# A change to a kernel

A Trainium2 kernel in raw Bass. Each change is traced through the code before it is run; then its result is given, and at the end why.

## The inputs

From the reference program:

~~~python
kernel_name = 'mk_prb_d1_jaxref_r8_eb7d6d'
~~~

The reference program's inputs, by name, type and shape:

~~~text
L0_attn_x: float32 [4, 1024, 128]
L0_attn_norm_g: float32 [128]
L0_attn_norm_b: float32 [128]
L0_attn_qw: float32 [128, 128]
L0_attn_kw: float32 [128, 128]
L0_attn_vw: float32 [128, 128]
L0_attn_ow: float32 [128, 128]
L0_attn_ob: float32 [128]
L0_attn_ffn_norm_g: float32 [128]
L0_attn_ffn_norm_b: float32 [128]
L0_attn_w1: float32 [256, 128]
L0_attn_b1: float32 [256]
L0_attn_w2: float32 [128, 256]
L0_attn_b2: float32 [128]
L0_ffn_wqkv: float32 [2, 128, 1536]
L0_ffn_q_scale: float32 [2, 64]
L0_ffn_k_scale: float32 [2, 64]
L0_ffn_wo: float32 [2, 512, 128]
L0_ffn_ln_g: float32 [2, 128]
L0_ffn_ln_b: float32 [2, 128]
L0_ffn_w1: float32 [2, 128, 682]
L0_ffn_b1: float32 [2, 682]
L0_ffn_w2: float32 [2, 341, 128]
L0_ffn_b2: float32 [2, 128]
~~~

## The kernel

This version passes the check below. Parts that the changes do not touch are left out, as marked.

~~~python
from contextlib import ExitStack
import concourse.bass as bass
import numpy as np
from concourse import mybir
F32 = mybir.dt.float32
BF16 = mybir.dt.bfloat16
ALU = mybir.AluOpType
ACT = mybir.ActivationFunctionType
AX = mybir.AxisListType
P = 128
NB = 4
T = 1024
NT = T // P
D = 128
RH, RD = 16, 8
BL = 32
NBL = P // BL
NG = 4
DEPTH = 2
H, DH = 8, 64
INNER = H * DH
WIN = 64
HID = int(D * 4 * 2 / 3)
CHUNKS = [(0, 128), (128, 128), (256, HID - 256)]
NC = len(CHUNKS)
EPS = 1e-5
MASKED = -1e30
C_ID, C_GRP, C_GQ, C_GK, C_BD, C_VM, C_CAUSAL = 0, 128, 256, 384, 512, 640, 768
C_HM = C_CAUSAL + BL
C_GM, C_SD = C_HM + NG, C_HM + 2 * NG
C_END = C_SD + 1
MASK_END = 3 * P + WIN
# ... lines 33 to 66 left out
    before = (i[:WIN, None] <= i[None, :WIN])
# ... lines 68 to 74 left out
def need(eng, sem, value):
    if isinstance(value, int) and value <= 0:
        return
    eng.wait_ge(sem, value)
def program(nc, a, out):
    with ExitStack() as ctx:
        def sb(name, shape, dt=F32):
            return ctx.enter_context(nc.sbuf_tensor(name, shape, dt))
        def sem(name):
            return ctx.enter_context(nc.semaphore(name))
        cst = sb("cst", [P, C_END])
        ident = cst[:, C_ID:C_ID + P]
# ... lines 87 to 93 left out
        group_mask = cst[:, C_GM:C_GM + NG]
# ... lines 95 to 110 left out
        COLS = {"ng": 0, "nb": 1, "ob": 2, "fg": 3, "fb": 4, "b1a": 5, "b2a": 7,
                "lg": 8, "lb": 10, "b2": 12}
        def c(name, k=0):
            return col[:, COLS[name] + k:COLS[name] + k + 1]
# ... lines 115 to 144 left out
        pr = sb("pr", [P, 2, H, P])
        prT = sb("prT", [P, H, P])
        rec = sb("rec", [P, 2, 4])
        o = sb("o", [P, INNER])
        oT = sb("oT", [P, 4, P])
        xr = sb("xr", [P, NB, 1 + P])
        lmv = sb("lmv", [P, NB, 2])
        lbst = sb("lbst", [P, NB, 6])
        lvar = sb("lvar", [P, NB])
        lrs = sb("lrs", [P, NB])
        hn = sb("hn", [P, NB, D])
        hs = hn
        hnT = sb("hnT", [P, NB * P])
        gg = sb("gg", [P, 2, NB * P])
        hf = hidden[:, :].rearrange("p (k n) -> p k n", k=NC)
        xa = sb("xa", [P, NB, P])
        asq = sb("asq", [P, P])
        ass = sb("ass", [P, 2, 2])
        ars = sb("ars", [P, 2, 2])
        aqk = sb("aqk", [P, 2, 2, P])
        avm = sb("avm", [P, 2, NBL, P])
        aqkT = sb("aqkT", [P, 2, 2, P])
        araw = pr[:, :, :, :].rearrange("p u h n -> p (u h) n")[:, 0:8, :]
        state = sb("state", [P, NB, BL])
        vx = m2[:, 0, :].rearrange("p (u c n) -> p u c n", u=2, c=NBL)
        kx = sq[:, :].rearrange("p (u c j n) -> p u c j n", u=2, c=NBL, j=NG)
        qx = prT[:, :, :].rearrange("p h n -> p (h n)").rearrange("p (u c g n) -> p u c g n", u=2, c=NBL, g=NG)
        sm = m1[:, 0, :].rearrange("p (u c g n) -> p u c g n", u=2, c=NBL, g=NG)
        before = sb("before", [P, NB, NBL, BL])
        ayT = gg[:, 0, :]
        att = before[:, :, :, :].rearrange("p b c n -> p b (c n)")
        afh = avm[:, :, :, :].rearrange("p u c n -> p u (c n)")
        value_weights = aT[:, 2, :].rearrange("p (g h d) -> p g h d", g=NG, h=NG)
        fin = aqk[:, :, :, :].rearrange("p u g n -> p (u g) n")
        xs = sb("xs", [P, NB, D])
        osb = aqkT[:, :, :, :].rearrange("p u g n -> p (u g) n")
        pQK = ctx.enter_context(nc.psum_tensor("pQK", [P, 1024], F32))
        pV = ctx.enter_context(nc.psum_tensor("pV", [P, 512], F32))
        pT = ctx.enter_context(nc.psum_tensor("pT", [P, 1024], F32))
        pS = ctx.enter_context(nc.psum_tensor("pS", [P, 1024], F32))
        pM = ctx.enter_context(nc.psum_tensor("pM", [P, 512], F32))
        ffn_banks = (pT, pS, pT)
        xn_banks = (pM, pV)
        qkv_banks = (pV[:, :], pT[:, 512:1024])
        pY = pS[:, 512:1024]
        def score_bank(b):
            return pQK[:, 512 * (b % 2):512 * (b % 2) + 512]
        x_ld = [sem(f"x_ld{b}") for b in range(NB)]
        cst_ld, tab_ld, aw_ld, wqkv_ld, w1_ld, w_ld, gain_ld, col_ld = (
            sem(n) for n in ("cst_ld", "tab_ld", "aw_ld", "wqkv_ld", "w1_ld", "w_ld", "gain_ld", "col_ld"))
        memset_done, mask_done = sem("memset_done"), sem("mask_done")
        xst_done, st_done, var_done, rstd_done, xn_done, xnt_mm, xnt_ev, cs_done = (
            sem(n) for n in ("xst_done", "st_done", "var_done", "rstd_done", "xn_done", "xnt_mm", "xnt_ev", "cs_done"))
        awt_mm, awt_ev, be_mm, be_done, w1g_done, rope_done = (
            sem(n) for n in ("awt_mm", "awt_ev", "be_mm", "be_done", "w1g_done", "rope_done"))
        gn = [{n: sem(f"gn{k}_{n}") for n in ("agg", "dve", "mm", "var", "rs", "done")} for k in range(2)]
        LS = {n: sem(n) for n in (
            "carried", "v_kept", "h_ready", "qk_mm", "v_mm", "sq_done", "ss_done", "mul_done", "max_ss", "rn_done", "add_done",
            "qkn_done", "t_mm", "t_ev", "v_ev", "s_mm", "mx_done", "sub_done", "exp_done",
            "pt_mm", "pt_ev", "o_mm", "rec_done", "o_done", "ot_mm", "ot_ev", "wo_mm", "xr_carried", "xr_done", "hs",
            "ln_mm", "ln_bst", "ln_st", "ln_eps", "ln_rs", "hn_done", "hnt_mm", "hnt_ev", "ag_mm", "gelu_done",
            "hf_done", "w2_mm", "x2_done")}
        A = {n: sem(f"a_{n}") for n in (
            "xa", "qkv_mm", "sqq", "v", "floor", "rs", "qk", "t_mm", "t_ev", "vx_mm", "vx", "kx", "qx", "st_mm", "sm",
            "kv_mm", "kvm", "y_mm", "yt", "faded", "state", "ow_mm", "x1", "cs")}
        G = {n: sem(f"g_{n}") for n in ("xa", "w1_mm", "silu", "w2_mm", "att", "fin", "fin_mm", "xs", "osb", "out")}
        x_steps = a["L0_attn_x"].rearrange("b (t p) d -> t p b d", p=P)
        out_steps = out.rearrange("b (t p) d -> t p b d", p=P)
        block = ctx.enter_context(nc.Block())
        def need_apart(eng, sem, value):
            if isinstance(value, int):
                return need(eng, sem, value)
            register = eng.to_reg(value)
            eng.wait_ge(cst_ld, 32)
            eng.wait_ge(sem, register)
        def counted(eng, value):
            return value if isinstance(value, int) else eng.to_reg(value)
        def is_second_norm(new, k):
            return new and new[0] == 1 and isinstance(new[1], int) and (new[1], k) == (0, 3)
        def step_count(step):
            return NT * step[0] + step[1]
        def count(step, b):
            return NB * step_count(step) + b
        def is_first(step):
            return isinstance(step[1], int) and step[1] == 0
        def is_start(step):
            return step[0] == 0 and is_first(step)
        def at(new, old, k):
            step = new if k >= 0 else old
            return (step, k % NB, count(step, k % NB)) if step else None
        def run_bodies(eng, body):
            body((0, 0), None, None)
            body((0, 1), (0, 0), None)
            with eng.Fori(2, NT) as t:
                body((0, t), (0, t - 1), (0, t - 2))
            body((1, 0), (0, NT - 1), (0, NT - 2))
            body((1, 1), (1, 0), (0, NT - 1))
            with eng.Fori(2, NT) as t:
                body((1, t), (1, t - 1), (1, t - 2))
            body(None, (1, NT - 1), (1, NT - 2))
            body(None, None, (1, NT - 1))
        @block.sync
        def _(sp):
# ... lines 248 to 258 left out
            sp.dma_start(xs[:, :, :], x_steps[0]).then_inc(G["xs"], 16)
            sp.wait_ge(G["osb"], 1)
            sp.dma_start(out_steps[0], osb[:, :, :]).then_inc(G["out"], 16)
            with sp.Fori(1, NT) as t:
                sp.wait_ge(G["out"], 16 * t)
                sp.dma_start(xs[:, :, :], x_steps[t]).then_inc(G["xs"], 16)
                sp.wait_ge(G["osb"], t + 1)
                sp.dma_start(out_steps[t], osb[:, :, :]).then_inc(G["out"], 16)
            sp.wait_ge(G["out"], 16 * NT)
        def pool_slot(eng, new, old, k):
            S = LS
# ... lines 270 to 281 left out
            if new:
                n = count(new, k)
                pool_norm(eng, n, k)
                pool_add(eng, n, k)
                pool_scale(eng, n, k)
        def pool_norm(eng, n, k):
            S = LS
            need_apart(eng, S["ss_done"], n + 1)
            eng.tensor_scalar(rn[:, k % 2, :], ss[:, k % 2, :], 1e-24, None, ALU.max).then_inc(S["max_ss"], 1)
            eng.wait_ge(S["max_ss"], n + 1)
            eng.tensor_tensor(rn[:, k % 2, :], rn[:, k % 2, :], half_neg[:, 0:2 * H], ALU.pow).then_inc(S["rn_done"], 1)
        def pool_ln(eng, step):
            S, ct = LS, step_count(step)
            need_apart(eng, S["ln_st"], NB * ct + NB)
            eng.tensor_scalar(lvar[:, :], lmv[:, :, 1], EPS, None, ALU.add).then_inc(S["ln_eps"], 1)
            eng.wait_ge(S["ln_eps"], ct + 1)
            eng.tensor_tensor(lrs[:, :], lvar[:, :], half_neg[:, 0:NB], ALU.pow).then_inc(S["ln_rs"], 1)
        def pool_add(eng, n, k):
            S = LS
            eng.wait_ge(S["mul_done"], 2 * n + 2)
            eng.tensor_tensor(m1[:, k % 2, :], m1[:, k % 2, :], m2[:, k % 2, :], ALU.add).then_inc(S["add_done"], 1)
        def pool_scale(eng, n, k):
            S = LS
            eng.wait_ge(S["add_done"], n + 1)
            eng.wait_ge(S["rn_done"], n + 1)
            need(eng, S["t_mm"], 2 * (n - 1))
            eng.tensor_tensor(qkn[:, k % 2, :].rearrange("p (h d) -> p h d", d=DH),
                              m1[:, k % 2, :].rearrange("p (h d) -> p h d", d=DH),
                              rn[:, k % 2, :].unsqueeze(2).broadcast_to([P, 2 * H, DH]),
                              ALU.mult).then_inc(S["qkn_done"], 1)
        def pool_retention_norm(eng, t, b):
            n = 4 * t + b
            need_apart(eng, A["sqq"], 2 * n + 2)
            eng.tensor_scalar(ars[:, b % 2, :], ass[:, b % 2, :], 1e-24, None, ALU.max).then_inc(A["floor"], 1)
            eng.wait_ge(A["floor"], n + 1)
            eng.tensor_tensor(ars[:, b % 2, :], ars[:, b % 2, :], half_neg[:, 0:2], ALU.pow).then_inc(A["rs"], 1)
        def pool_retention(eng, t, old):
            last = NB - 1
            n = count((0, t), last)
            eng.wait_ge(LS["ss_done"], n + 1)
            for b in range(NB):
                pool_mask_qk(eng, t, b)
                if b == 0:
                    pool_retention_norm(eng, t, 1)
                if b + 2 < NB:
                    pool_retention_norm(eng, t, b + 2)
            if old:
                pool_ln(eng, old)
            pool_norm(eng, n, last)
            pool_add(eng, n, last)
            pool_scale(eng, n, last)
            pool_state(eng, t)
        def pool_state(eng, t):
            eng.wait_ge(A["y_mm"], 4 * t + 4)
            eng.tensor_tensor(state[:, :, :], state[:, :, :], state_decay.unsqueeze(2).broadcast_to([P, NB, BL]),
                              ALU.mult).then_inc(A["faded"], 1)
            eng.wait_ge(A["faded"], t + 1)
            eng.tensor_tensor(state[:, :, :], state[:, :, :], before[:, :, NBL - 1, :], ALU.add).then_inc(A["state"], 1)
        def pool_mask_qk(eng, t, b):
            n = 4 * t + b
            shape = [P, NBL, NG, BL]
            eng.wait_ge(A["t_ev"], n + 1)
            need(eng, A["st_mm"], n - 1)
            eng.tensor_tensor(kx[:, b % 2, :, :, :],
                              aqkT[:, b % 2, 1, :].rearrange("p (c n) -> p c n", c=NBL).unsqueeze(2).broadcast_to(shape),
                              place_mask.unsqueeze(1).unsqueeze(3).broadcast_to(shape), ALU.mult).then_inc(A["kx"], 1)
            need(eng, A["y_mm"], n - 1)
            eng.tensor_tensor(qx[:, b % 2, :, :, :],
                              aqkT[:, b % 2, 0, :].rearrange("p (c n) -> p c n", c=NBL).unsqueeze(2).broadcast_to(shape),
                              group_mask.unsqueeze(1).unsqueeze(3).broadcast_to(shape), ALU.mult).then_inc(A["qx"], 1)
        def pool_group_norm(eng, k):
            g = gn[k]
            eng.wait_ge(g["var"], 1)
            eng.tensor_tensor(grs[:, :], gtmp[:, 0, :], half_neg[:, 0:NB], ALU.pow).then_inc(g["rs"], 1)
        @block.gpsimd
        def _(eng):
            eng.memset(half_neg[:, :], -0.5).then_inc(memset_done, 1)
            eng.memset(state[:, :, :], 0.0).then_inc(memset_done, 1)
            eng.memset(avm[:, :, :, :], 0.0).then_inc(memset_done, 1)
            eng.memset(xnT[:, :, 0:1], 0.0).then_inc(memset_done, 1)
            eng.memset(x2T[:, :, 0:1], 0.0).then_inc(memset_done, 1)
            for b in range(NB):
                eng.memset(kT[b][:, :, P:P + WIN], 0.0).then_inc(memset_done, 1)
                eng.memset(vmix[b][:, :, 0:DH], 0.0).then_inc(memset_done, 1)
                eng.memset(vown[b][:, :, DH:DH + 1], 1.0).then_inc(memset_done, 1)
                eng.memset(vmix[b][:, :, DH:DH + 1], 1.0).then_inc(memset_done, 1)
            eng.memset(xr[:, :, 0:1], 0.0).then_inc(memset_done, 1)
            eng.wait_ge(memset_done, 6 + 4 * NB)
            for half in range(2):
                steps = slice(half * NT // 2, (half + 1) * NT // 2)
                eng.wait_ge(st_done, NB * steps.stop)
# ... lines 373 to 379 left out
            for l in range(DEPTH):
                for g in range(2):
                    eng.tensor_tensor(rope[l][:, :, g, :], tab[:, :, g, :],
                                      gain[:, l, g, :].unsqueeze(1).broadcast_to([P, NT, DH]),
                                      ALU.mult).then_inc(rope_done, 1)
                    for s in range(2):
                        eng.tensor_tensor(rope[l][:, :, 2 + g, 32 * s:32 * s + 32], tab[:, :, 2 + g, 32 * s:32 * s + 32],
                                          gain[:, l, g, 32 - 32 * s:64 - 32 * s].unsqueeze(1).broadcast_to([P, NT, 32]),
                                          ALU.mult).then_inc(rope_done, 1)
            def body(new, old, ff):
                for k in range(NB):
                    if k == 1 and new and is_start(new):
                        pool_group_norm(eng, 0)
                    if is_second_norm(new, k):
                        pool_group_norm(eng, 1)
                    pool_slot(eng, new, old, k)
                if new and new[0] == 0:
                    pool_retention(eng, new[1], old)
            run_bodies(eng, body)
        def act_load_table(eng, function):
            place = (ACT.Gelu, ACT.Silu, ACT.Exp).index(function)
            eng.activation(warm[:, place:place + 1], half_neg[:, 0:1], function)
        def act_shift(eng, step, b):
            src = xnT if step[0] == 0 else x2T
            need(eng, LS["qk_mm"], count(step, b) - 3)
            for rows, back in ((slice(0, 64), 0), (slice(64, P), 1)):
                eng.activation(hT[rows, b, :], src[rows, b, bass.ds(step[1] * P + 1 - back, P)],
                               ACT.Copy).then_inc(LS["h_ready"], 1)
        def act_slot(eng, new, old, ff, k):
            S = LS
# ... lines 410 to 420 left out
            if turned:
                step, b, m = turned
                eng.wait_ge(S["t_mm"], 2 * m + 1)
                if not is_start(step):
                    eng.wait_ge(S["carried"], m - 3)
                eng.activation(kT[b][:, :, 0:P], pT[:, 512:1024].rearrange("p (c n) -> p c n", c=4), ACT.Copy).then_inc(S["t_ev"], 1)
                eng.wait_ge(S["t_mm"], 2 * m + 2)
                eng.activation(qT[:, :, :], pT[:, 0:512].rearrange("p (c n) -> p c n", c=4), ACT.Copy).then_inc(S["t_ev"], 1)
            if new:
                if not is_start(new):
                    need(eng, S["o_mm"], n - 3)
                    eng.activation(vmix[k][64:P, :, 0:DH], vown[k][64:P, :, 0:DH], ACT.Copy).then_inc(S["v_kept"], 1)
                    eng.activation(kT[k][:, :, P:P + WIN], kT[k][:, :, WIN:P], ACT.Copy).then_inc(S["carried"], 1)
                if k < NB - 1:
                    act_shift(eng, new, k + 1)
# ... lines 436 to 438 left out
                values = pV[:, :].rearrange("p (h d) -> p h d", h=H)
                eng.activation(vown[k][:, :, 0:DH], values, ACT.Copy).then_inc(S["v_ev"], 1)
                eng.activation(vmix[k][0:64, :, 0:DH], values[0:64], ACT.Copy).then_inc(S["v_ev"], 1)
            if ff and ff[0] == 1 and k == 1:
                act_block_ffn(eng, ff[1])
                act_load_table(eng, ACT.Exp)
            weighted = at(new, old, k - 3)
            if weighted:
                eng.wait_ge(S["pt_mm"], weighted[2] + 1)
                eng.activation(prT[:, :, :], pT[:, :].rearrange("p (h n) -> p h n", h=H), ACT.Copy).then_inc(S["pt_ev"], 1)
            if k > 0:
                act_output(eng, old, k)
            if ff and k == 0:
                eng.wait_ge(S["hnt_mm"], step_count(ff) + 1)
                eng.activation(hnT[:, :], pM[:, :], ACT.Copy).then_inc(S["hnt_ev"], 1)
            if k == NB - 1 and new and new[0] == 0:
                act_retention_project(eng, new[1], 0)
# ... lines 456 to 476 left out
        def act_retention_in(eng, t):
            need_apart(eng, A["vx_mm"], 4 * t)
            for b in range(NB):
                eng.activation(xa[:, b, :], xnT[:, b, bass.ds(t * P + 1, P)], ACT.Identity, bias=gsh[0][:, b:b + 1],
                               scale=gsc[0][:, b:b + 1]).then_inc(A["xa"], 1)
        def act_shift_residual(eng, step):
            S = LS
            eng.wait_ge(S["xr_done"], count(step, NB - 1) + 1)
            need(eng, S["hnt_mm"], step_count(step))
            eng.activation(hs[0:64, :, :], xr[0:64, :, 1:1 + P], ACT.Copy).then_inc(S["hs"], 1)
            eng.activation(hs[64:P, :, :], xr[64:P, :, 0:P], ACT.Copy).then_inc(S["hs"], 1)
        def act_exp(eng, b, n):
            eng.wait_ge(LS["sub_done"], n + 1)
            eng.activation(pr[:, b % 2, :, :], pr[:, b % 2, :, :], ACT.Exp).then_inc(LS["exp_done"], 1)
        def act_output(eng, step, b):
            if step:
                eng.wait_ge(LS["ot_mm"], count(step, b) + 1)
                bank = pV if b == 0 else pM
                eng.activation(oT[:, :, :], bank[:, :].rearrange("p (c n) -> p c n", c=4), ACT.Copy).then_inc(LS["ot_ev"], 1)
        def act_gelu(eng, step, k):
            S, l, ct, m = LS, step[0], step_count(step), CHUNKS[k][1]
            eng.wait_ge(S["ag_mm"], NC * ct + k + 1)
            if k >= 2:
                eng.wait_ge(S["hf_done"], NC * ct + k - 1)
            eng.activation(gg[0:m, k % 2, :], ffn_banks[k][0:m, 512:1024], ACT.Gelu,
                           bias=b1e[0:m, l, 1, k:k + 1]).then_inc(S["gelu_done"], 1)
        def act_retention_project(eng, t, b):
            n = 4 * t + b
            bank = qkv_banks[b % 2]
            eng.wait_ge(A["qkv_mm"], n + 1)
            need(eng, A["rs"], n - 1)
            for g in range(2):
                need(eng, A["sqq"], 2 * n + g)
                eng.activation(asq[:, :], bank[:, g * P:(g + 1) * P], ACT.Square,
                               accum_out=ass[:, b % 2, g:g + 1]).then_inc(A["sqq"], 1)
            need(eng, A["kv_mm"], n - 1)
            for c_ in range(NBL):
                rows = slice(0, (c_ + 1) * BL)
                copied = eng.activation(avm[rows, b % 2, c_, :], bank[rows, 2 * P:3 * P], ACT.Copy)
            copied.then_inc(A["v"], 1)
        def act_retention(eng, t, old):
            for k in range(NB):
                n = 4 * t + k
                eng.wait_ge(A["t_mm"], n + 1)
                need(eng, A["qx"], n - 1)
                eng.activation(aqkT[:, k % 2, :, :], pM[:, 0:256].rearrange("p (g n) -> p g n", g=2),
                               ACT.Copy).then_inc(A["t_ev"], 1)
                if k == 0:
                    act_retention_project(eng, t, 1)
                    act_exp(eng, 1, count((0, t), 1))
                    if old:
                        act_shift_residual(eng, old)
                if k + 2 < NB:
                    act_retention_project(eng, t, k + 2)
            eng.wait_ge(A["y_mm"], 4 * t + 4)
            eng.activation(ayT, pY, ACT.Copy).then_inc(A["yt"], 1)
        def act_block_ffn(eng, t):
            for j in range(2):
                eng.wait_ge(G["w1_mm"], 2 * t + j + 1)
                eng.activation(afh[:, j, :], pQK[:, j * 512:(j + 1) * 512], ACT.Silu, bias=c("b1a", j)).then_inc(G["silu"], 1)
        @block.scalar
        def _(eng):
            eng.dma_start(cst[:, :], a["k_cst"]).then_inc(cst_ld, 16)
            eng.dma_start(mask32, a["k_mask"]).then_inc(cst_ld, 16)
            for k, n in enumerate(("qw", "kw", "vw", "ow")):
                eng.dma_start(araw[:, k, :], a["L0_attn_" + n]).then_inc(aw_ld, 16)
            eng.dma_start(araw[:, 4:6, :], a["L0_attn_w1"].rearrange("(c p) d -> p c d", p=P)).then_inc(aw_ld, 16)
            eng.dma_start(araw[:, 6:8, :], a["L0_attn_w2"].rearrange("p (c d) -> p c d", c=2)).then_inc(aw_ld, 16)
            def column(name, ap, k=1):
                with nc.allow_non_contiguous_dma(reason="one value per partition"):
                    eng.dma_start(col[:, COLS[name]:COLS[name] + k], ap).then_inc(col_ld, 16)
# ... lines 548 to 553 left out
            for g, n in enumerate(("q_scale", "k_scale")):
                for l in range(DEPTH):
                    eng.dma_start(gain[:, l, g, :], a["L0_ffn_" + n][l:l + 1, :].broadcast_to([P, DH])).then_inc(gain_ld, 16)
            with nc.allow_non_contiguous_dma(reason="one value per partition"):
                for l in range(DEPTH):
# ... lines 559 to 562 left out
            for g in range(2):
                eng.wait_ge(awt_mm, g + 1)
                eng.activation(aT[:, 4 * g:4 * g + 4, :], pT[:, 512 * g:512 * g + 512].rearrange("p (k n) -> p k n", k=4),
                               ACT.Copy).then_inc(awt_ev, 1)
            eng.wait_ge(memset_done, 4)
            with eng.Fori(0, NT // 2) as half:
                for u in range(2):
                    t = 2 * half + u
                    eng.wait_ge(xnt_mm, t + 1)
                    eng.activation(xnT[:, :, bass.ds(t * P + 1, P)], xn_banks[u][:, :].rearrange("p (b n) -> p b n", b=NB),
                                   ACT.Copy).then_inc(xnt_ev, 1)
            eng.wait_ge(memset_done, 6 + 4 * NB)
            def body(new, old, ff):
                for k in range(NB):
                    if k == NB - 1 and new and is_start(new):
                        eng.wait_ge(be_done, 2)
                        eng.wait_ge(col_ld, 16 * 18)
                    act_slot(eng, new, old, ff, k)
                if new and new[0] == 0:
                    act_retention(eng, new[1], old)
            run_bodies(eng, body)
        def dve_rotate(eng, step, k, weighted, ff=None, normed=None):
# ... lines 585 to 601 left out
            for i, (m, src, by, sizes) in enumerate(((m1, qk, cos, {"d": DH}), (m2, rot, sin, {"s": 2, "d": 32}))):
                shape = "p (g h d) -> p g h d" if i == 0 else "p (g h s d) -> p g h s d"
                eng.tensor_tensor(m[:, k % 2, :].rearrange(shape, g=2, h=H, **sizes), src, by,
                                  ALU.mult).then_inc(S["mul_done"], 1)
                if i == 0 and ff:
                    dve_hidden(eng, ff, 1)
        def dve_scores(eng, b, n):
            S = LS
            eng.wait_ge(S["s_mm"], n + 1)
            sc = pS[:, :].rearrange("p (h n) -> p h n", h=H)
            eng.tensor_reduce(mx[:, :], sc, AX.X, ALU.max).then_inc(S["mx_done"], 1)
            eng.wait_ge(S["mx_done"], n + 1)
            eng.tensor_tensor(pr[:, b % 2, :, :], sc, mx[:, :].unsqueeze(2).broadcast_to([P, H, P]),
                              ALU.subtract).then_inc(S["sub_done"], 1)
        def dve_output(eng, n):
            S = LS
            po = pS[:, :].rearrange("p (g z) -> p g z", g=2)[:, :, 0:4 * (DH + 1)].rearrange("p g (h d) -> p g h d", h=4)
            eng.wait_ge(S["o_mm"], n + 1)
            eng.reciprocal(rec[:, :, :], po[:, :, :, DH]).then_inc(S["rec_done"], 1)
            eng.wait_ge(S["rec_done"], n + 1)
            eng.tensor_tensor(o[:, :].rearrange("p (c g d) -> p g c d", g=2, d=DH), po[:, :, :, 0:DH],
                              rec[:, :, :].unsqueeze(3).broadcast_to([P, 2, 4, DH]), ALU.mult).then_inc(S["o_done"], 1)
        def dve_residual(eng, step, b):
            S, (l, t), n = LS, step, count(step, b)
            src = xnT if l == 0 else x2T
            eng.wait_ge(S["wo_mm"], n + 1)
            if not is_start(step):
                eng.wait_ge(S["xr_carried"], step_count(step))
            eng.tensor_tensor(xr[:, b, 1:1 + P], (pV if b == 0 else pM)[:, 0:P], src[:, b, bass.ds(t * P + 1, P)],
                              ALU.add).then_inc(S["xr_done"], 1)
# ... lines 632 to 671 left out
        def dve_ln(eng, step):
            S, ct = LS, step_count(step)
            eng.wait_ge(S["ln_mm"], ct + 1)
            for b in range(NB):
                eng.bn_stats(lbst[:, b, :], pM[:, b * D:(b + 1) * D]).then_inc(S["ln_bst"], 1)
            need_apart(eng, S["ln_bst"], NB * ct + NB)
            for b in range(NB):
                eng.bn_aggr(lmv[:, b, :], lbst[:, b, :]).then_inc(S["ln_st"], 1)
        def dve_ln_apply(eng, step):
            S, ct = LS, step_count(step)
            eng.wait_ge(S["ln_rs"], ct + 1)
            for b in range(NB):
                eng.tensor_scalar(hn[:, b, :], pM[:, b * D:(b + 1) * D], lmv[:, b, 0:1], lrs[:, b:b + 1],
                                  ALU.subtract, ALU.mult).then_inc(S["hn_done"], 1)
        def dve_hidden(eng, step, k):
            S, l, ct = LS, step[0], step_count(step)
            m, pag = CHUNKS[k][1], ffn_banks[k]
            eng.wait_ge(S["gelu_done"], NC * ct + k + 1)
            eng.scalar_tensor_tensor(out=hf[0:m, k, :], in0=pag[0:m, 0:512], scalar=b1e[0:m, l, 0, k:k + 1],
                                     in1=gg[0:m, k % 2, :], op0=ALU.add, op1=ALU.mult).then_inc(S["hf_done"], 1)
        def dve_ffn_out(eng, step):
            S, (l, t), ct = LS, step, step_count(step)
            eng.wait_ge(S["w2_mm"], ct + 1)
            dst = x2T[:, :, bass.ds(t * P + 1, P)] if l == 0 else fin[:, :, :]
            eng.scalar_tensor_tensor(out=dst, in0=pM[:, :].rearrange("p (b n) -> p b n", b=NB), scalar=c("b2", l),
                                     in1=xr[:, :, 1:1 + P], op0=ALU.add, op1=ALU.add).then_inc(S["x2_done"], 1)
        def dve_retention_qk(eng, t, b):
            n = 4 * t + b
            eng.wait_ge(A["rs"], n + 1)
            eng.wait_ge(A["v"], n + 1)
            need(eng, A["kv_mm"], n - 1)
            for g, dec in enumerate((decay_q, decay_k)):
                eng.scalar_tensor_tensor(out=aqk[:, b % 2, g, :], in0=qkv_banks[b % 2][:, g * P:(g + 1) * P],
                                         scalar=ars[:, b % 2, g:g + 1], in1=dec, op0=ALU.mult,
                                         op1=ALU.mult).then_inc(A["qk"], 1)
        def dve_retention(eng, t, old):
            eng.wait_ge(LS["qkn_done"], 4 * t + 3)
            for k in range(NB + 1):
                if k > 0:
                    dve_block_scores(eng, t, k - 1)
                if k < NB:
                    n = 4 * t + k
                    shape = [P, NBL * NG, NG, RD]
                    eng.wait_ge(A["vx_mm"], n + 1)
                    need(eng, A["y_mm"], n - 1)
                    eng.tensor_tensor(vx[:, k % 2, :, :].rearrange("p c (g h d) -> p (c g) h d", g=NG, h=NG),
                                      pT[:, 0:P].rearrange("p (m d) -> p m d", d=RD).unsqueeze(2).broadcast_to(shape),
                                      value_mask.unsqueeze(1).broadcast_to(shape), ALU.mult).then_inc(A["vx"], 1)
                    eng.wait_ge(A["kv_mm"], n + 1)
                    need(eng, A["state"], t)
                    eng.tensor_tensor(before[:, k, :, :], pS[:, 0:P].rearrange("p (c n) -> p c n", c=NBL),
                                      same_head, ALU.mult).then_inc(A["kvm"], 1)
                if k == 0:
                    dve_retention_qk(eng, t, 1)
                if k + 2 < NB:
                    dve_retention_qk(eng, t, k + 2)
                if k == NB - 1 and old:
                    dve_ln(eng, old)
        def dve_block_scores(eng, t, b):
            n = 4 * t + b
            eng.wait_ge(A["st_mm"], n + 1)
            need(eng, A["y_mm"], n - 1)
            eng.tensor_tensor(sm[:, b % 2, :, :, :],
                              score_bank(b).rearrange("p (c g n) -> p c g n", c=NBL, g=NG),
                              causal.unsqueeze(1).unsqueeze(1).broadcast_to([P, NBL, NG, BL]),
                              ALU.mult).then_inc(A["sm"], 1)
        def dve_retention_out(eng, t):
            eng.wait_ge(A["ow_mm"], t + 1)
            eng.scalar_tensor_tensor(out=x1T[:, :, bass.ds(t * P, P)], in0=pS[:, 0:512].rearrange("p (b n) -> p b n", b=NB),
                                     scalar=c("ob"), in1=xnT[:, :, bass.ds(t * P + 1, P)], op0=ALU.add,
                                     op1=ALU.add).then_inc(A["x1"], 1)
            eng.wait_ge(A["x1"], t + 1)
            for b in range(NB):
                eng.bn_stats(cbst[1][:, b, t, :], x1T[:, b, bass.ds(t * P, P)]).then_inc(A["cs"], 1)
        def dve_block_in(eng, t):
            for b in range(NB):
                eng.tensor_scalar(xa[:, b, :], x1T[:, b, bass.ds(t * P, P)], gsc[1][:, b:b + 1], gsh[1][:, b:b + 1],
                                  ALU.mult, ALU.add).then_inc(G["xa"], 1)
        def dve_block_out(eng, t):
            eng.wait_ge(G["w2_mm"], t + 1)
            eng.scalar_tensor_tensor(out=att[:, :, :], in0=pM[:, :].rearrange("p (b n) -> p b n", b=NB), scalar=c("b2a"),
                                     in1=x1T[:, :, bass.ds(t * P, P)], op0=ALU.add, op1=ALU.add).then_inc(G["att"], 1)
            eng.wait_ge(LS["x2_done"], NT + t + 1)
            eng.wait_ge(G["att"], t + 1)
            eng.tensor_tensor(fin[:, :, :], fin[:, :, :], att[:, :, :], ALU.add).then_inc(G["fin"], 1)
        def dve_final(eng, t):
            eng.wait_ge(G["fin_mm"], t + 1)
            eng.wait_ge(G["xs"], 16 * t + 16)
            eng.tensor_tensor(osb[:, :, :], pM[:, :].rearrange("p (b d) -> p b d", b=NB), xs[:, :, :],
                              ALU.add).then_inc(G["osb"], 1)
        def dve_group_norm(eng, k, gain_col, bias_col):
            g = gn[k]
# ... lines 764 to 767 left out
            def then(ins):
                steps[0] += 1
                ins.then_inc(g["dve"], 1)
                eng.wait_ge(g["dve"], steps[0])
# ... lines 772 to 778 left out
            eng.tensor_scalar(gtmp[:, 0, :], gtmp[:, 0, :], EPS, None, ALU.add).then_inc(g["var"], 1)
            eng.wait_ge(g["rs"], 1)
            then(eng.tensor_scalar(gsc[k][:, :], grs[:, :], gain_col, None, ALU.mult))
            then(eng.tensor_tensor(gtmp[:, 1, :], gst[:, 0, :], gsc[k][:, :], ALU.mult))
            eng.tensor_scalar(gsh[k][:, :], gtmp[:, 1, :], -1.0, bias_col, ALU.mult, ALU.add).then_inc(g["done"], 1)
            eng.wait_ge(g["done"], 1)
        @block.vector
        def _(eng):
# ... lines 787 to 799 left out
            def normalize(half):
                for u in range(2):
                    t = 2 * half + u
                    need(eng, xnt_mm, t - 1)
                    for b in range(NB):
                        eng.tensor_scalar(xn[:, u, b, :], x[:, b, t, :], mv[:, t, b, 0:1], rstd[:, t, b:b + 1],
                                          ALU.subtract, ALU.mult).then_inc(xn_done, 1)
            for half in range(NT // 4):
                normalize(half)
# ... lines 809 to 812 left out
            def input_stats():
                eng.wait_ge(xnt_ev, NT)
                for b in range(NB):
                    for h in range(2):
                        eng.bn_stats(cbst[0][:, b, h, :], xnT[:, b, 1 + h * T // 2:1 + (h + 1) * T // 2]).then_inc(cs_done, 1)
                eng.wait_ge(cs_done, NB * 2)
            def bias_into_ffn():
                eng.wait_ge(w1_ld, 16 * DEPTH)
                eng.wait_ge(col_ld, 16 * (10 + 8))
                eng.wait_ge(be_mm, 1)
                pb = pM[:, 0:2 * DEPTH * NC].rearrange("p (l s k) -> p l s k", l=DEPTH, s=2)
                last = HID - 256
                eng.tensor_tensor(b1e[:, :, :, 0:2], pb[:, :, :, 0:2], b1c[:, :, :, 0:2], ALU.add).then_inc(be_done, 1)
                eng.tensor_tensor(b1e[0:last, :, :, 2], pb[0:last, :, :, 2], b1c[0:last, :, :, 2], ALU.add).then_inc(be_done, 1)
            def gain_into_ffn():
                for l in range(DEPTH):
                    eng.tensor_scalar(w1[:, l, :], w1[:, l, :], c("lg", l), None, ALU.mult).then_inc(w1g_done, 1)
            def body(new, old, ff):
                for k in range(NB):
# ... lines 832 to 846 left out
        def pe_turn(eng, b, n):
            S = LS
            eng.wait_ge(S["qkn_done"], n + 1)
            need(eng, S["t_ev"], 2 * n)
            need(eng, S["pt_ev"], n - 1)
            for half in (1, 0):
                for j in range(4 * half, 4 * half + 4):
                    mm = eng.transpose(pT[:, j * P:(j + 1) * P], qkn[:, b % 2, j * P:(j + 1) * P], ident)
                mm.then_inc(S["t_mm"], 1)
        def pe_scores(eng, step, b, n):
            S = LS
            evicted, subtracted, weighed = (counted(eng, v) for v in (2 * n + 2, n, n - 1))
            eng.wait_ge(mask_done, 1)
            eng.wait_ge(S["t_ev"], evicted)
            need(eng, S["sub_done"], subtracted)
            need(eng, S["o_done"], weighed)
# ... lines 863 to 884 left out
        def pe_turn_weights(eng, b, n, turned):
            S = LS
            eng.wait_ge(S["exp_done"], n + 1)
            need(eng, S["pt_ev"], n)
            if turned:
                eng.wait_ge(S["t_ev"], 2 * (n + 2))
            for j in range(8):
                mm = eng.transpose(pT[:, j * P:(j + 1) * P], pr[:, b % 2, j, :], ident)
            mm.then_inc(S["pt_mm"], 1)
        def pe_values(eng, b, n, turned):
            S = LS
# ... lines 896 to 908 left out
        def pe_turn_output(eng, n, bank=pM):
            S = LS
            eng.wait_ge(S["o_done"], n + 1)
            need(eng, S["xr_done"], n)
            for j in range(4):
                mm = eng.transpose(bank[:, j * P:(j + 1) * P], o[:, j * P:(j + 1) * P], ident)
            mm.then_inc(S["ot_mm"], 1)
        def pe_wo(eng, l, n, bank=pM):
            eng.wait_ge(LS["ot_ev"], n + 1)
            for j in range(4):
                mm = eng.matmul(bank[:, 0:P], wo[:, l, j, :], oT[:, j, :], start=(j == 0), stop=(j == 3))
            mm.then_inc(LS["wo_mm"], 1)
        def pe_slot(eng, new, old, ff, k):
            S = LS
# ... lines 923 to 936 left out
            if k == 1 and block_ffn:
                need(eng, S["mul_done"], 2 * n if new else 0)
                eng.wait_ge(G["xa"], 4 * ff[1] + 4)
                for j in range(2):
                    eng.matmul(pQK[:, j * 512:(j + 1) * 512], aT[:, 4 + j, :], xa[:, :, :], start=True,
# ... lines 942 to 952 left out
            if k > 0 and old:
# ... lines 954 to 957 left out
                if k == 3 and block_ffn:
                    eng.wait_ge(G["osb"], ff[1] + 1)
                pe_turn_output(eng, count(old, k))
            if k == NB - 1 and new and new[0] == 0:
# ... lines 962 to 994 left out
            if k == 2 and block_ffn:
# ... lines 996 to 998 left out
                for b in range(NB):
                    mm = eng.transpose(pM[:, b * P:(b + 1) * P], fin[:, b, :], ident)
                mm.then_inc(G["fin_mm"], 1)
            if k == NB - 1 and old and not (new and new[0] == 0):
                pe_ln(eng, old)
        def pe_ln(eng, step):
            S = LS
            eng.wait_ge(S["hs"], 2 * step_count(step) + 2)
            for b in range(NB):
                mm = eng.transpose(pM[:, b * P:(b + 1) * P], hs[:, b, :], ident)
            mm.then_inc(S["ln_mm"], 1)
        def pe_hidden(eng, step, chunks, turned, weighted):
# ... lines 1011 to 1025 left out
        def pe_ffn_out(eng, step, other):
            S, l, ct = LS, step[0], step_count(step)
            for k, (lo, m) in enumerate(CHUNKS):
                if k == NC - 1:
                    other()
                eng.wait_ge(S["hf_done"], NC * ct + k + 1)
                mm = eng.matmul(pM[:, :], w2[0:m, l, k, :], hf[0:m, k, :], start=(k == 0), stop=(k == NC - 1))
            mm.then_inc(S["w2_mm"], 1)
        def pe_retention_project(eng, t, b):
            n = 4 * t + b
            if b == 0:
                eng.wait_ge(A["xa"], 4 * t + 4)
                eng.wait_ge(LS["v_ev"], 2 * (4 * t + 4))
            need(eng, A["qk"], 2 * (n - 1))
            eng.matmul(qkv_banks[b % 2][:, 0:3 * P], xa[:, b, :], aT[:, 0:3, :], start=True,
                       stop=True).then_inc(A["qkv_mm"], 1)
        def pe_retention(eng, t, old):
            eng.wait_ge(LS["pt_ev"], 4 * t + 1)
            if old:
                eng.wait_ge(LS["xr_done"], count(old, NB - 1) + 1)
            for k in range(NB + 1):
                if k < NB:
                    n = 4 * t + k
                    eng.wait_ge(A["qk"], 2 * n + 2)
                    need(eng, A["t_ev"], n)
                    for g in range(2):
                        mm = eng.transpose(pM[:, g * P:(g + 1) * P], aqk[:, k % 2, g, :], ident)
                    mm.then_inc(A["t_mm"], 1)
                if k == 0:
                    pe_retention_project(eng, t, 1)
                if k > 0:
                    pe_block_scores(eng, t, k - 1)
                if k + 2 < NB:
                    pe_retention_project(eng, t, k + 2)
                if k == NB - 1 and old:
                    eng.wait_ge(A["t_ev"], 4 * t + 4)
                    pe_ln(eng, old)
                if k < NB:
                    pe_block_values(eng, t, k)
                    pe_block_sums(eng, t, k)
                if k > 0:
                    pe_block_output(eng, t, k - 1)
        def pe_block_values(eng, t, b):
            need(eng, A["vx"], 4 * t + b)
            for c_ in range(NBL):
                for j in range(NG):
                    mm = eng.matmul(pT[BL * j:BL * j + BL, c_ * BL:(c_ + 1) * BL], xa[:, b, c_ * BL:(c_ + 1) * BL],
                                    value_weights[:, :, j, :], start=True, stop=True)
            mm.then_inc(A["vx_mm"], 1)
        def pe_block_sums(eng, t, b):
            if b == 0:
                eng.wait_ge(LS["o_done"], 4 * t + 1)
            need(eng, A["kvm"], 4 * t + b)
            for g in range(NG):
                cols = slice(BL * g, BL * g + BL)
                mm = eng.matmul(pS[cols, 0:P].rearrange("p (c n) -> p c n", c=NBL), aqk[:, b % 2, 1, cols],
                                avm[:, b % 2, :, cols], start=True, stop=True)
            mm.then_inc(A["kv_mm"], 1)
        def pe_block_output(eng, t, b):
            n = 4 * t + b
            need(eng, A["state"], t)
            for g in range(NG):
                rows = slice(BL * g, BL * g + BL)
                eng.matmul(pY[rows, b * P:(b + 1) * P].rearrange("p (c n) -> p c n", c=NBL), state[:, b, :],
                           qx[:, b % 2, :, g, :], start=True, stop=False, skip_group_check=True)
            eng.wait_ge(A["kvm"], n + 1)
            for c_ in range(1, NBL):
                for g in range(NG):
                    rows, col0 = slice(BL * g, BL * g + BL), b * P + c_ * BL
                    eng.matmul(pY[rows, col0:col0 + BL], before[:, b, c_ - 1, :], qx[:, b % 2, c_, g, :], start=False,
                               stop=False, skip_group_check=True)
            eng.wait_ge(A["vx"], n + 1)
            eng.wait_ge(A["sm"], n + 1)
            for c_ in range(NBL):
                for g in range(NG):
                    rows, col0 = slice(BL * g, BL * g + BL), b * P + c_ * BL
                    mm = eng.matmul(pY[rows, col0:col0 + BL], vx[:, b % 2, c_, rows], sm[:, b % 2, c_, g, :],
                                    start=False, stop=True, skip_group_check=True)
            mm.then_inc(A["y_mm"], 1)
        def pe_block_scores(eng, t, b):
            n = 4 * t + b
            if b == 0:
                eng.wait_ge(LS["mul_done"], 8 * t + 8)
            eng.wait_ge(A["kx"], n + 1)
            eng.wait_ge(A["qx"], n + 1)
            need(eng, A["sm"], n - 1)
            for c_ in range(NBL):
                mm = eng.matmul(score_bank(b)[:, c_ * P:(c_ + 1) * P], kx[:, b % 2, c_, :, :], qx[:, b % 2, c_, :, :],
                                start=True, stop=True)
            mm.then_inc(A["st_mm"], 1)
        def pe_retention_out(eng, t):
            eng.wait_ge(A["yt"], t + 1)
            eng.matmul(pS[:, 0:512], aT[:, 3, :], ayT[:, :], start=True, stop=True).then_inc(A["ow_mm"], 1)
        def pe_group_norm(eng, k):
            eng.wait_ge(gn[k]["dve"], 3)
            eng.matmul((pM, pV)[k][:, 0:2 * NB], group_avg, cst2[:, :, :], start=True, stop=True).then_inc(gn[k]["mm"], 1)
        @block.tensor
        def _(eng):
# ... lines 1124 to 1129 left out
            def transpose_normalized(half):
                for u in range(2):
                    t = 2 * half + u
                    eng.wait_ge(xn_done, 4 * t + 4)
                    need(eng, xnt_ev, t - 1)
                    for b in range(NB):
                        mm = eng.transpose(xn_banks[u][:, b * P:(b + 1) * P], xn[:, u, b, :], ident)
                    mm.then_inc(xnt_mm, 1)
# ... lines 1138 to 1140 left out
            def bias_through_w1():
                eng.wait_ge(w1_ld, 16 * DEPTH)
                eng.wait_ge(col_ld, 16 * (10 + 8))
                for l in range(DEPTH):
                    for s in range(2):
                        for k, (lo, m) in enumerate(CHUNKS):
                            place = (l * 2 + s) * NC + k
                            mm = eng.matmul(pM[0:m, place:place + 1], w1[:, l, s * HID + lo:s * HID + lo + m], c("lb", l),
                                            start=True, stop=True)
                mm.then_inc(be_mm, 1)
# ... lines 1151 to 1173 left out
_INS = ["L0_attn_x", "L0_attn_norm_g", "L0_attn_norm_b", "L0_attn_qw", "L0_attn_kw", "L0_attn_vw", "L0_attn_ow",
# ... lines 1175 to 1177 left out
def kernel(**inputs):
# ... lines 1179 to 1184 left out
    aps = {n: nc.dram_tensor("in_" + n, v.shape, mybir.dt.from_np(v.dtype), kind="ExternalInput").ap()
           for n, v in arrays.items()}
    out = nc.dram_tensor("out_0", (NB, T, D), F32, kind="ExternalOutput").ap()
# ... lines 1188 to 1191 left out
~~~

## The check

Each version is built for the chip and then run in the instruction-level simulator with its race detector on. The run must end, and the outputs must be finite and agree with the reference within bounds. A version can fail by a data race, a semaphore race, a deadlock, NaN or inf, wrong values, a read of memory that it has not written, or a refusal by the build. The simulator fills memory that was never written with NaN and refuses most reads of bytes that still belong to an earlier tile.

## Change 1, to the kernel above

~~~diff
--- before.py
+++ after.py
@@ -163,7 +163,8 @@
         ars = sb("ars", [P, 2, 2])
         aqk = sb("aqk", [P, 2, 2, P])
         avm = sb("avm", [P, 2, NBL, P])
-        aqkT = sb("aqkT", [P, 2, 2, P])
+        osb = sb("osb", [P, NB, D])
+        akT = osb[:, 0:2, :]
         araw = pr[:, :, :, :].rearrange("p u h n -> p (u h) n")[:, 0:8, :]
         state = sb("state", [P, NB, BL])
         vx = m2[:, 0, :].rearrange("p (u c n) -> p u c n", u=2, c=NBL)
@@ -177,7 +178,6 @@
         value_weights = aT[:, 2, :].rearrange("p (g h d) -> p g h d", g=NG, h=NG)
         fin = aqk[:, :, :, :].rearrange("p u g n -> p (u g) n")
         xs = sb("xs", [P, NB, D])
-        osb = aqkT[:, :, :, :].rearrange("p u g n -> p (u g) n")
         pQK = ctx.enter_context(nc.psum_tensor("pQK", [P, 1024], F32))
         pV = ctx.enter_context(nc.psum_tensor("pV", [P, 512], F32))
         pT = ctx.enter_context(nc.psum_tensor("pT", [P, 1024], F32))
@@ -320,15 +320,17 @@
             n = count((0, t), last)
             eng.wait_ge(LS["ss_done"], n + 1)
             for b in range(NB):
-                pool_mask_qk(eng, t, b)
+                pool_mask_keys(eng, t, b)
                 if b == 0:
                     pool_retention_norm(eng, t, 1)
                 if b + 2 < NB:
                     pool_retention_norm(eng, t, b + 2)
+                if b == 1:
+                    pool_norm(eng, n, last)
+                if b == 2:
+                    pool_add(eng, n, last)
             if old:
                 pool_ln(eng, old)
-            pool_norm(eng, n, last)
-            pool_add(eng, n, last)
             pool_scale(eng, n, last)
             pool_state(eng, t)
         def pool_state(eng, t):
@@ -337,18 +339,14 @@
                               ALU.mult).then_inc(A["faded"], 1)
             eng.wait_ge(A["faded"], t + 1)
             eng.tensor_tensor(state[:, :, :], state[:, :, :], before[:, :, NBL - 1, :], ALU.add).then_inc(A["state"], 1)
-        def pool_mask_qk(eng, t, b):
+        def pool_mask_keys(eng, t, b):
             n = 4 * t + b
             shape = [P, NBL, NG, BL]
             eng.wait_ge(A["t_ev"], n + 1)
             need(eng, A["st_mm"], n - 1)
             eng.tensor_tensor(kx[:, b % 2, :, :, :],
-                              aqkT[:, b % 2, 1, :].rearrange("p (c n) -> p c n", c=NBL).unsqueeze(2).broadcast_to(shape),
+                              akT[:, b % 2, :].rearrange("p (c n) -> p c n", c=NBL).unsqueeze(2).broadcast_to(shape),
                               place_mask.unsqueeze(1).unsqueeze(3).broadcast_to(shape), ALU.mult).then_inc(A["kx"], 1)
-            need(eng, A["y_mm"], n - 1)
-            eng.tensor_tensor(qx[:, b % 2, :, :, :],
-                              aqkT[:, b % 2, 0, :].rearrange("p (c n) -> p c n", c=NBL).unsqueeze(2).broadcast_to(shape),
-                              group_mask.unsqueeze(1).unsqueeze(3).broadcast_to(shape), ALU.mult).then_inc(A["qx"], 1)
         def pool_group_norm(eng, k):
             g = gn[k]
             eng.wait_ge(g["var"], 1)
@@ -518,9 +516,8 @@
             for k in range(NB):
                 n = 4 * t + k
                 eng.wait_ge(A["t_mm"], n + 1)
-                need(eng, A["qx"], n - 1)
-                eng.activation(aqkT[:, k % 2, :, :], pM[:, 0:256].rearrange("p (g n) -> p g n", g=2),
-                               ACT.Copy).then_inc(A["t_ev"], 1)
+                need(eng, A["kx"], n - 1)
+                eng.activation(akT[:, k % 2, :], pM[:, P:2 * P], ACT.Copy).then_inc(A["t_ev"], 1)
                 if k == 0:
                     act_retention_project(eng, t, 1)
                     act_exp(eng, 1, count((0, t), 1))
@@ -704,9 +701,19 @@
                 eng.scalar_tensor_tensor(out=aqk[:, b % 2, g, :], in0=qkv_banks[b % 2][:, g * P:(g + 1) * P],
                                          scalar=ars[:, b % 2, g:g + 1], in1=dec, op0=ALU.mult,
                                          op1=ALU.mult).then_inc(A["qk"], 1)
+        def dve_group_queries(eng, t, b):
+            n = 4 * t + b
+            shape = [P, NBL, NG, BL]
+            eng.wait_ge(A["t_mm"], n + 1)
+            need(eng, A["y_mm"], n - 1)
+            eng.tensor_tensor(qx[:, b % 2, :, :, :],
+                              pM[:, 0:P].rearrange("p (c n) -> p c n", c=NBL).unsqueeze(2).broadcast_to(shape),
+                              group_mask.unsqueeze(1).unsqueeze(3).broadcast_to(shape), ALU.mult).then_inc(A["qx"], 1)
         def dve_retention(eng, t, old):
             eng.wait_ge(LS["qkn_done"], 4 * t + 3)
             for k in range(NB + 1):
+                if k < NB:
+                    dve_group_queries(eng, t, k)
                 if k > 0:
                     dve_block_scores(eng, t, k - 1)
                 if k < NB:
@@ -1048,6 +1055,7 @@
                     n = 4 * t + k
                     eng.wait_ge(A["qk"], 2 * n + 2)
                     need(eng, A["t_ev"], n)
+                    need(eng, A["qx"], n)
                     for g in range(2):
                         mm = eng.transpose(pM[:, g * P:(g + 1) * P], aqk[:, k % 2, g, :], ident)
                     mm.then_inc(A["t_mm"], 1)
@@ -1059,6 +1067,7 @@
                     pe_retention_project(eng, t, k + 2)
                 if k == NB - 1 and old:
                     eng.wait_ge(A["t_ev"], 4 * t + 4)
+                    eng.wait_ge(A["qx"], 4 * t + 4)
                     pe_ln(eng, old)
                 if k < NB:
                     pe_block_values(eng, t, k)
~~~

### Trace

1. Hunks in order.
 - `aqkT` [P,2,2,P] becomes `osb` [P,NB,D], with `akT = osb[:, 0:2, :]`. The old `osb` alias goes.
 - Pool: `pool_mask_keys` keeps only the `kx` half. `pool_norm` moves to b == 1 and `pool_add` to b == 2.
 - ACT: evicts only `pM[:, P:2 * P]` into `akT`, and its need changes from `A["qx"]` to `A["kx"]`.
 - DVE: new `dve_group_queries` reads `pM[:, 0:P]`, writes `qx`, increments `A["qx"]`, and is called first at each k < NB.
 - PE: two added waits on `A["qx"]`, before the transposes into `pM` and before `pe_ln`.

2. Space and shapes. `aqkT` took 2·2·128·4 = 2048 bytes per partition, and `osb` takes 4·128·4 = 2048. Growth is zero. `akT[:, b % 2, :]` is [P,128], rearranged to c=4, n=32 and broadcast to [P,4,4,32]. `dve_final` writes all four osb slots only for layer 1 steps, while `akT` is written only when `new[0] == 0`. At body (1,1) `ff` is (0,7), so no layer 1 `ff` coincides with a layer 0 `new`. The lifetimes are disjoint as printed.

3. Operand legality. The DVE `tensor_tensor` has one PSUM input (`pM`) and one SBUF input (`group_mask`), with SBUF output, all fp32. The Trainium skill's PSUM page limits VectorE to one PSUM tensor input, and this respects it. Pool never touches `pM`.

4. Does the reordered wait hang DVE? For t=0, k=0: `dve_group_queries` waits t_mm ≥ 1. PE raises it after qk ≥ 2, before `pe_block_values(0)`, on which DVE waited already (`vx_mm` ≥ 1). For k=1: t_mm ≥ 2 needs qk ≥ 4 (DVE issued it in iteration 0), t_ev ≥ 1 and qx ≥ 1. PE issues those transposes before `pe_block_scores(0)`, so placing queries(1) ahead of `dve_block_scores(0)` follows PE's order. For k=2: `y_mm` ≥ 1 comes from `pe_block_output(0)`, at the end of PE iteration 1. That needs sm 1, kvm 1 and vx 1, all issued by DVE no later than iteration 1. For k=3: y_mm ≥ 2 follows likewise. At k=4 no query is issued. No cycle there.

5. Is the Pool order safe? At b=1, `pool_norm` needs `ss_done` ≥ n+1, already awaited at the head of `pool_retention`. At b=2, `pool_add` needs `mul_done` ≥ 2n+2 = 8 for t=0. PE's first `pe_block_scores` already waits 8t+8 = 8 and kx(2) itself does not depend on `pool_add`. It touches `m1[:,1]` and `m2[:,1]`, whereas `sm` and `vx` lie in slot 0. `pool_ln` still waits `ln_st`, which comes from DVE's k=3 `dve_ln` after PE's `pe_ln`; PE there needs t_ev 4t+4 and qx 4t+4. Neither depends on `pool_ln` or `pool_scale`. The `rn` slot 1 reader (`pool_scale` of block 1) is the same engine, which issues block 2's `max_ss` increment after that reader and waits for it before it writes the slot again.

6. Overwrites of `akT` and `qx`. ACT at k=2, t=0 needs kx ≥ 1, the reader of slot 0, so `akT` closes. DVE at k=2 needs y_mm ≥ 1, the last PE read of `qx` slot 0. `pe_block_scores(0)` reads earlier on PE, whose matmuls complete in order. First write of `qx` over `prT`: t_mm follows PE's `pt_ev` wait and earlier PE reads in program order (pe_slot is partly left out). Before, Pool hung on the same t_mm through t_ev, and the direct wait carries the same history.

7. Overwrites of `pM`. PE's transposes at k=1 wait `t_ev` ≥ 1 and `qx` ≥ 1, so both readers have finished. For t with `old`, `pe_ln` waits both at 4t+4. With no `old`, PE's final `pe_block_scores(3)` waits qx ≥ 4 and kx ≥ 4 before any later PE write of pM. PE against either reader is ordered.

8. Are the two readers of `pM` ordered against each other? `pM` is [P,512] fp32, which is 2048 bytes, exactly one bank. ACT executes `eng.wait_ge(A["t_mm"], n + 1)`, `need(eng, A["kx"], n - 1)`, and reads columns 128–255. DVE executes `eng.wait_ge(A["t_mm"], n + 1)`, `need(eng, A["y_mm"], n - 1)`, and reads columns 0–127. Both cover all 128 partitions, hence all four quadrants. Trial t=0, k=0: the needs are −1 and vanish, so both engines are released by t_mm = 1. ACT has no `A["qx"]` wait in `act_retention`; DVE has no `A["t_ev"]` wait in `dve_group_queries`.

9. Could an indirect edge order them? ACT t_ev(0) would have to precede DVE qx(0), or the reverse. `y_mm` ≥ n−1 at k=2 implies kx(0), therefore t_ev(0), not t_ev(2). PE's need of t_ev n and qx n concerns block n−1 only. At k=3, ACT's kx ≥ 2 says nothing of qx(3). So for every n the pair stays concurrent: after t_mm each engine proceeds on its own. DVE at k=0 may arrive late after preceding work, yet that is timing, not order.

10. Does a read against a read matter? The Trainium skill's PSUM page states that ScalarE-read with VectorE-read on one bank and quadrant raises `PSUM_COLLISION`, disjoint columns included, and returns wrong data. The printed code elsewhere keeps such pairs apart: `dve_retention_qk` waits `A["v"]`, after ACT's last read of the same `qkv_banks` bank, and `dve_hidden` reads the bank beside the one `act_gelu` reads. In the old version only ACT read `pM` here, so no pair existed.

11. Weighing. Values, space, hang and reuse of `akT`, `qx` and `pM` by writers all close. The open place is the ACT and DVE reads of the single `pM` bank on one `t_mm` release, first met at t=0, k=0. The forecast is a PSUM bank conflict reported as a race; the residual doubt is whether the detector counts two reads of one bank.

Verdict before the run: it fails with a data race (chance of passing: 24 in 100).

### Result

The version failed with a data race.

~~~text
PsumBankConflict: PSUM bank conflict (core 0): DVE READ(pM) and the earlier Activation READ(pM) both use PSUM bank 7, partitions 0-31, and nothing orders them: the earlier instruction is Activation instruction #77 and engine DVE is only synchronized with Activation instructions through #76.
Prior Instruction I-750 : ACT Activation wait:S[a_t_mm]>=1 out=[dt.float32@osb_set:[[512, 128], [1, 128]]] in=[dt.float32@pM_set+128:[[512, 128], [1, 128]], 0, 1, 0] func=ActivationFunctionType.Copy  update:S[a_t_ev]++1
Current Instruction I-2424 : DVE TensorTensor wait:S[a_t_mm]>=1 out=[dt.float32@prT_set:[[1024, 128], [1, 512]]] in=[dt.float32@pM_set:[[512, 128], [32, 4], [0, 4], [1, 32]], dt.float32@cst_set+804:[[809, 128], [0, 4], [1, 4], [0, 32]]] op=AluOpType.mult  update:S[a_qx]++1
~~~

## Trying a fix

Step 8 found this: at n = 0, instruction #77, ACT's copy from `pM` that raises `a_t_ev`, and DVE's I-2424 both wait only for `a_t_mm` ≥ 1. `dve_group_queries` must wait for `A["t_ev"]` at n + 1, which also carries the transposes' history.

~~~diff
--- before.py
+++ after.py
@@ -705,5 +705,5 @@
             n = 4 * t + b
             shape = [P, NBL, NG, BL]
-            eng.wait_ge(A["t_mm"], n + 1)
+            eng.wait_ge(A["t_ev"], n + 1)
             need(eng, A["y_mm"], n - 1)
             eng.tensor_tensor(qx[:, b % 2, :, :, :],
~~~

ACT's copy of block n now precedes DVE's read, and the next copy follows it through PE's `A["qx"]` wait before the transposes. The new risk is a cycle. ACT's copy of block 1 needs `kv_mm` ≥ 1 and `qk` ≥ 4, and block 2's needs `kv_mm` ≥ 2 and `kx` ≥ 1; DVE issues its part of these before the wait concerned. The history of `prT` arrives through ACT. What remains is mostly left-out lines or a hidden second fault. Chance of passing: 86 in 100.

The patched version passed the check.

The run confirms that ordering DVE's read of `pM` after ACT's copy clears the conflict and brings no deadlock; the patched version was not run on a chip. The patch cures the fault and keeps the whole change. It gives up the overlap of the two reads: each query mask now starts after ACT's copy of that block. The other direction, ACT waiting for `A["qx"]` at n + 1 before its copy, looks possible from the printed code but was not run.

## Why change 1 failed

The rule is from the Trainium skill's PSUM page: two engines on one bank and quadrant must be ordered, reads against reads included. There it was measured to raise `PSUM_COLLISION` and return wrong data when the accesses overlap, so a run on a chip could go wrong too (this kernel: not run there). Before the change ACT alone evicted both halves, and Pool masked them from SBUF.

The trace in hindsight. The forecast was right, and steps 8 to 10 decided it. The doubt in step 11, whether two reads of one bank count, is settled by the message.

Step 4 has a false clause: "before `pe_block_values(0)`, on which DVE waited already (`vx_mm` ≥ 1)". In the changed loop `dve_group_queries` runs first at k=0, and the `vx_mm` wait comes after it. The no-cycle finding for k=0 still follows, since in the printed `pe_retention` `t_mm` 1 waits only for `pt_ev` 1 and `qk` 2, and neither needs that query mask. The patched version ran to the end with DVE waiting on the later `t_ev`.

Step 2 on when `dve_final` runs, and step 6 on the first write over `prT`, rest partly on left-out lines; the passing run reported nothing at either place.

To carry over. When a PSUM tile's eviction is split between ACT and DVE, check whether both reads fall in one bank and quadrant with only the producer's semaphore releasing them; disjoint columns do not help, and the two reads need an order, separate banks or separate quadrants.
